# Cross-attention with residual, LayerNorm and a quantised gated feed-forward layer

A Trainium2 kernel in Tile, and a series of changes to it. Each change is traced through the code, then its result is given.

The 32 batches are handled as 16 pairs of 128 partitions, two pairs to a set and four pairs to a block. An opening section under `tc.manual_schedule()` runs attention for the first block while weights, zero points and scales are loaded; a loop of 118 rounds then interleaves `gate_up` and `down` of one block with `attention_steps` of the next. TensorE does the products into PSUM, ScalarE and VectorE evacuate and scale them, and GpSimd does the power, the softmax division and most of the integer subtraction on the weights. The attention parts live in the tiles of `place`, which every later set reuses, and the residual rows are written to `x1_dram`. Tile derives the semaphores from the traced order of accesses, `issue_after` adds ordering on one engine, and a flag from `check_bounds` selects a slow path under `tc.If`.

## The inputs

The reference program's inputs, by name, type and shape:

~~~text
x: float32 [32, 64, 512]
ctx_4096: float32 [32, 64, 512]
L0_xattn_Wq: float32 [64, 64]
L0_xattn_bq: float32 [64]
L0_xattn_Wk: float32 [64, 64]
L0_xattn_bk: float32 [64]
L0_xattn_Wv: float32 [64, 64]
L0_xattn_bv: float32 [64]
L0_xattn_Wo: float32 [64, 64]
L0_xattn_bo: float32 [64]
L0_ffn_gate_w: int32 [512, 1792]
L0_ffn_gate_z: int32 [4, 1792]
L0_ffn_gate_s: float32 [4, 1792]
L0_ffn_up_w: int32 [512, 1792]
L0_ffn_up_z: int32 [4, 1792]
L0_ffn_up_s: float32 [4, 1792]
L0_ffn_down_w: int32 [1792, 512]
L0_ffn_down_z: int32 [14, 512]
L0_ffn_down_s: float32 [14, 512]
~~~

## The kernel

This version passes the check below.

~~~python
from contextlib import ExitStack, contextmanager
import concourse.bass as bass
import concourse.tile as tile
from concourse import mybir
from concourse.bass import ts
from concourse.masks import make_identity
from concourse._compat import with_exitstack
F32 = mybir.dt.float32
F32R = mybir.dt.float32r
I32 = mybir.dt.int32
U8 = mybir.dt.uint8
BF16 = mybir.dt.bfloat16
AF = mybir.ActivationFunctionType
ALU = mybir.AluOpType
AX = mybir.AxisListType
EPS = 1e-5
N_MAX = 3840.0
S_MIN, S_MAX = 2.0**-40, 2.0**40
@with_exitstack
def kernel_body(
    ctx: ExitStack,
    tc: tile.TileContext,
    x: bass.AP,
    ctx_4096: bass.AP,
    Wq: bass.AP,
    bq: bass.AP,
    Wk: bass.AP,
    bk: bass.AP,
    Wv: bass.AP,
    bv: bass.AP,
    Wo: bass.AP,
    bo: bass.AP,
    gate_w: bass.AP,
    gate_z: bass.AP,
    gate_s: bass.AP,
    up_w: bass.AP,
    up_z: bass.AP,
    up_s: bass.AP,
    down_w: bass.AP,
    down_z: bass.AP,
    down_s: bass.AP,
    out: bass.AP,
):
    nc = tc.nc
    B, D, L = x.shape
    I = gate_w.shape[1]
    P = 128
    NH, HD = 8, L // 8
    KT = L // P
    FC = I // P
    LC = L // P
    NPAIR = B // 2
    PB = 4
    NBLK = NPAIR // PB
    TB = PB * P
    SET = 2
    SCALE = 1.0 / HD**0.5
    x_rows = x.rearrange("(n b) d l -> (b d) n l", b=2)
    c_rows = ctx_4096.rearrange("(n b) d l -> (b d) n l", b=2)
    o_rows = out.rearrange("(n b) d l -> (b d) n l", b=2)
    dram = ctx.enter_context(tc.tile_pool(name="dram", bufs=1, space=bass.MemoryType.DRAM))
    x1_dram = dram.tile([P, NPAIR, L], F32, name="x1_dram")
    z16_dram = dram.tile([2, FC * L], BF16, name="z16_dram")
    z8_dram = dram.tile([FC * L], U8, name="z8_dram")
    keep = ctx.enter_context(tc.tile_pool(name="keep", bufs=1))
    flag = keep.tile([1, 1], I32, tag="flag", name="flag")
    ident = keep.tile([P, P], F32, tag="ident", name="ident")
    nhalf = keep.tile([P, 1], F32, tag="nhalf", name="nhalf")
    small = ctx.enter_context(tc.tile_pool(name="small", bufs=2 * SET))
    def ln_stats(src: bass.AP, name: str):
        st = small.tile([P, nc.vector.BN_STATS_DIM], F32, tag="st", name=f"st_{name}")
        mv = small.tile([P, nc.vector.BN_AGGR_DIM], F32, tag="mv", name=f"mv_{name}")
        rs = small.tile([P, 1], F32, tag="rs", name=f"rs_{name}")
        nc.vector.bn_stats(st, src)
        nc.vector.bn_aggr(mv, st)
        nc.vector.tensor_scalar(rs, mv[:, 1:2], EPS, None, ALU.add)
        return mv, rs
    def ln_scale(rs: bass.AP):
        return nc.gpsimd.tensor_tensor(rs, rs, nhalf, ALU.pow).ins
    def ln_apply(dst: bass.AP, src: bass.AP, mv: bass.AP, rs: bass.AP):
        nc.vector.tensor_scalar(dst, src, mv[:, 0:1], rs, ALU.subtract, ALU.mult)
    rows = ctx.enter_context(tc.tile_pool(name="rows", bufs=1))
    with ExitStack() as fast:
        const = fast.enter_context(tc.tile_pool(name="const", bufs=1))
        att = fast.enter_context(tc.tile_pool(name="att", bufs=1))
        blk = fast.enter_context(tc.tile_pool(name="blk", bufs=2))
        zeros = fast.enter_context(tc.tile_pool(name="zeros", bufs=1))
        xs, hTh, hTl = {}, {}, {}
        newest = {}
        def load_rows(j: int, pairs: list = [range(SET)]):
            xs[j] = rows.tile([P, SET, L], F32, tag="x", name=f"x_{j}", bufs=3)
            for some in pairs:
                load_pairs(xs[j], x_rows, j, some)
        def last_rows(p: int) -> bass.AP:
            return xs[p // SET][:, p % SET, :]
        def load_pairs(dst: bass.AP, src: bass.AP, j: int, some: range):
            a, b = some.start, some.stop
            return nc.sync.dma_start(dst[:, a:b, :], src[:, j * SET + a : j * SET + b, :]).ins
        WARM = 2
        PARTS = ("c", "xn", "k_eT", "q_e", "v")
        def places(pool):
            return {n: pool.tile([P, SET, L], F32, tag=n, name=f"{n}_set") for n in PARTS}
        NS = KT * FC
        z_nat = const.tile([NS, 3, P], I32, tag="z_nat", name="z_nat")
        z_16 = const.tile([NS, 2, P], BF16, tag="z_16", name="z_16")
        z_8 = const.tile([NS, P], U8, tag="z_8", name="z_8")
        z_rows = z16_dram.rearrange("m (g i) -> m g i", g=KT)
        def zeros_to_dram():
            nc.gpsimd.tensor_copy(z_16, z_nat[:, 0:2, :])
            nc.gpsimd.tensor_copy(z_8, z_nat[:, 2, :])
            nc.sync.dma_start(z16_dram.rearrange("m (q i) -> q m i", i=P), z_16)
            nc.sync.dma_start(z8_dram.rearrange("(q i) -> q i", i=P), z_8)
        make_identity(nc, ident)
        nc.gpsimd.memset(nhalf, -0.5)
        ones = const.tile([P, P], F32, tag="ones", name="ones")
        nc.gpsimd.memset(ones, 1.0)
        bias = const.tile([P, 2 * D + 2], F32, tag="bias", name="bias")
        bqk = bias[:, : 2 * D].rearrange("p (m d) -> p m d", m=2)
        bvo = bias[:, 2 * D :]
        CW = 512
        FIRST = 256
        wide = [(0, FIRST)] + [(c, CW) for c in range(FIRST, I, CW)]
        w_T = const.tile([P, 4, D], F32, tag="w_T", name="w_T")
        WK, WV, WQ, WO = range(4)
        def projection_loads():
            w_nat = early.tile([D, 5, D], F32, tag="w_nat", name="w_nat")
            b_nat = early.tile([1, 6, D], F32, tag="b_nat", name="b_nat")
            for i, w in enumerate((Wk, Wv, Wq, Wo)):
                nc.scalar.dma_start(w_nat[:, i, :], w)
            for i, b in ((1, bk), (0, bq), (2, bv), (4, bo)):
                nc.gpsimd.dma_start(b_nat[:, i, :], b.unsqueeze(0))
            nc.gpsimd.tensor_copy(w_nat[:, 4, :], w_nat[:, 0, :])
            for i in (2, 4):
                nc.scalar.copy(b_nat[:, i + 1, :], b_nat[:, i, :])
            return w_nat, b_nat
        def projections(w_nat: bass.AP):
            pw = ps0.tile([P, 2, CW], F32, tag="s", name="pw")[:, 0, : 4 * D]
            for i in range(4):
                nc.tensor.transpose(pw[:, ts(i, D)], w_nat[:, i : i + 2, :], ident[:D, :D])
            yield
            nc.scalar.copy(w_T.rearrange("p m d -> p (m d)"), pw)
        def biases(b_nat: bass.AP):
            pb = ps0.tile([P, 2, CW], F32, tag="s", name="pb")
            nc.tensor.matmul(
                pb[:, 0, : 2 * D],
                ones[0:1, :],
                b_nat[:, 0:2, :].rearrange("o m d -> o (m d)"),
                start=True,
                stop=True,
            )
            for i in range(2):
                nc.tensor.matmul(
                    pb[:, 0, 2 * D + i : 2 * D + i + 1],
                    b_nat[:, 2 * i + 2 : 2 * i + 4, :].rearrange("o m d -> o (m d)"),
                    ones[0:1, 0:1],
                    start=True,
                    stop=True,
                )
            yield
            nc.scalar.copy(bias, pb[:, 0, : 2 * D + 2])
        def proj(m: int, b: int) -> bass.AP:
            return w_T[ts(b, D), (m - b) % 4, :]
        s_all = const.tile([P, 3, NS], F32, tag="s_all", name="s_all")
        d_last = const.tile([P, LC], F32, tag="d_last", name="d_last")
        s_q = const.tile([P, 2, NS - FC], F32, tag="s_q", name="s_q")
        def scale_loads():
            s_nat = early.tile([NS, 3, P], F32, tag="s_nat", name="s_nat")
            for m, s in enumerate((gate_s, up_s, down_s)):
                nc.sync.dma_start(s_nat[:, m, :], s.rearrange("g (c p) -> (g c) p", p=P))
            return s_nat
        def scales(s_nat: bass.AP):
            pS = ps0.tile([P, 2, CW], F32, tag="s", name="pS")[:, 0, : 3 * NS]
            pS = pS.rearrange("p (m n) -> p m n", m=3)
            for m in range(3):
                nc.tensor.transpose(pS[:, m, :], s_nat[:, m, :], ident[:NS, :NS])
            yield
            nc.scalar.copy(s_all, pS)
        def quotients():
            s_inv = early.tile([P, 2, NS - FC], F32, tag="s_inv", name="s_inv")
            later = s_all[:, 0:2, FC:]
            nc.vector.scalar_tensor_tensor(s_inv, later, 0.0, later, ALU.is_equal, ALU.add)
            nc.vector.reciprocal(s_inv, s_inv)
            nc.vector.tensor_tensor(s_q, s_all[:, 0:2, : NS - FC], s_inv, ALU.mult)
        def last_quotients():
            d_inv = const.tile([P, LC], F32, tag="d_inv", name="d_inv")
            last = s_all[:, 2, NS - LC :]
            nc.vector.scalar_tensor_tensor(d_inv, last, 0.0, last, ALU.is_equal, ALU.add)
            nc.vector.reciprocal(d_inv, d_inv)
            nc.vector.tensor_tensor(d_last, s_all[:, 2, NS - 2 * LC : NS - LC], d_inv, ALU.mult)
        def gu_scale(m: int, g: int, f: int) -> bass.AP:
            n = g * FC + f
            return (s_q if g < KT - 1 else s_all)[:, m, n : n + 1]
        def d_scale(f: int, l: int) -> bass.AP:
            return s_all[:, 2, f * LC + l : f * LC + l + 1]
        ng = const.tile([P, KT, I], F32R, tag="ng", name="ng")
        nu = const.tile([P, KT, I], F32R, tag="nu", name="nu")
        nd = const.tile([P, FC, L], F32R, tag="nd", name="nd")
        n_sum = []
        gate_rows = gate_w.rearrange("(g p) i -> p g i", p=P)
        up_rows = up_w.rearrange("(g p) i -> p g i", p=P)
        down_rows = down_w.rearrange("(f p) l -> p f l", p=P)
        def load_wide(w: bass.AP, src: bass.AP, at: int, n: int):
            newest["POOL"] = nc.gpsimd.dma_start(w[:, :, at : at + n], src[:, :, at : at + n]).ins
        def load_down(at: int, n: int):
            fs = slice(at // P, (at + n) // P)
            newest["POOL"] = nc.gpsimd.dma_start(nd[:, fs, :], down_rows[:, fs, :]).ins
        def load_weights(at: int, n: int):
            load_wide(ng, gate_rows, at, n)
            load_wide(nu, up_rows, at, n)
            load_down(at, n)
        def load_zeros(at: int, n: int, pool=zeros):
            z16 = pool.tile([P, 2, KT, n], BF16, tag="z16", name=f"z16_{at}")
            for m in range(2):
                nc.sync.dma_start(z16[:, m], z_rows[m, :, at : at + n].partition_broadcast(P))
            return z16
        def load_down_zeros(at: int, n: int):
            z8 = zeros.tile([P, KT, CW], U8, tag="z8", name=f"z8_{at}")[:, : n // P, :]
            zd = z8_dram[at // P * L : (at + n) // P * L]
            nc.sync.dma_start(z8.rearrange("p f l -> p (f l)"), zd.partition_broadcast(P))
            return z8
        def weight_steps():
            for at, n in wide:
                if early_zeros:
                    z16 = early_zeros.pop(0)
                else:
                    z16 = load_zeros(at, n)
                    yield
                pieces = [(m, g) for g in range(KT) for m in range(2)]
                for m, g in pieces if at else sorted(pieces):
                    piece = (ng, nu)[m][:, g, at : at + n]
                    nc.gpsimd.tensor_tensor(
                        piece, piece.bitcast(F32), z16[:, m, g, :], ALU.subtract
                    )
                    yield
        def down_steps():
            for at, n in wide:
                z8 = load_down_zeros(at, n)
                if at:
                    yield
                for i in range(n // P):
                    piece = nd[:, at // P + i, :]
                    nc.vector.tensor_tensor(piece, piece.bitcast(F32), z8[:, i, :], ALU.subtract)
                    yield
        def top_steps():
            acc = zeros.tile([P, 2, KT, CW], BF16, tag="z16", name="squares")
            square, total = acc[:, 0, 0:2, :], acc[:, 0, 2:4, :]
            square = square.rearrange("p a b -> p (a b)").bitcast(F32)
            total = total.rearrange("p a b -> p (a b)").bitcast(F32)
            nc.gpsimd.memset(total, 0.0)
            n_sum.append(total)
            pieces = [m[:, g, at : at + n] for at, n in wide for g in range(KT) for m in (ng, nu)]
            pieces += [nd[:, f, :] for f in range(FC)]
            for piece in pieces:
                n, piece = piece.shape[1], piece.bitcast(F32)
                nc.gpsimd.tensor_tensor(square[:, :n], piece, piece, ALU.mult)
                yield
                nc.gpsimd.tensor_tensor(total[:, :n], total[:, :n], square[:, :n], ALU.add)
                yield
        @contextmanager
        def in_one_piece(rush: bool = True):
            with tc.manual_schedule(engines={mybir.EngineType.PE}), ExitStack() as ahead:
                yield lambda: ahead.enter_context(tc.high_priority()) if rush else None
        class Attention:
            def __init__(self, p: int, n: int, place: dict, banks):
                self.p, self.n, self.banks = p, n, banks
                i = p % SET
                self.x = xs[p // SET][:, i : i + n, :]
                self.at = {k: v[:, i : i + n, :] for k, v in place.items()}
                self.name = f"{p}" if n == 1 else f"{p}to{p + n - 1}"
            def tile(self, name: str):
                return self.banks(f"{name}_{self.name}")
            def quarters(self, name: str):
                n = self.n * KT
                two = self.tile(name)[:, :, : n * D]
                all_quarters = [(c, b, h) for c in range(n) for b in range(2) for h in range(2)]
                return two.rearrange("p b (n d) -> p b n d", d=D), all_quarters
            def by_bank(self, part: str):
                flat = self.at[part].rearrange("p i l -> p (i l)")
                return flat.rearrange("p (b n d) -> p b n d", b=2, d=D)
            def by_head(self, part):
                src = self.at[part] if isinstance(part, str) else part
                flat = src.rearrange("p i l -> p (i l)")
                return flat.rearrange("p (n h d) -> p n h d", h=2, d=D)
            def in_order(self):
                return in_one_piece(self.n > 1)
            def stats(self):
                n = self.n
                st = small.tile(
                    [P, n, nc.vector.BN_STATS_DIM], F32, tag="st", name=f"st_{self.name}"
                )
                self.mv = small.tile(
                    [P, n, nc.vector.BN_AGGR_DIM], F32, tag="mv", name=f"mv_{self.name}"
                )
                self.rs = small.tile([P, n], F32, tag="rs", name=f"rs_{self.name}")
                for i in range(n):
                    nc.vector.bn_stats(st[:, i, :], self.x[:, i, :])
                    nc.vector.bn_aggr(self.mv[:, i, :], st[:, i, :])
                nc.vector.tensor_scalar(self.rs, self.mv[:, :, 1], EPS, None, ALU.add)
            def scale(self):
                by = nhalf.to_broadcast([P, self.n])
                newest["POOL"] = nc.gpsimd.tensor_tensor(self.rs, self.rs, by, ALU.pow).ins
            def apply(self):
                for i in range(self.n):
                    ln_apply(
                        self.at["xn"][:, i, :],
                        self.x[:, i, :],
                        self.mv[:, i, :],
                        self.rs[:, i : i + 1],
                    )
            stats2, scale2 = stats, scale
            def apply2(self):
                if not PB <= self.p < 2 * PB:
                    return self.apply()
                less = small.tile([P, self.n], F32, tag="less", name=f"less_{self.name}")
                nc.vector.scalar_tensor_tensor(
                    less, self.mv[:, :, 0], -1.0, self.rs, ALU.mult, ALU.mult
                )
                for i in range(self.n):
                    nc.scalar.activation(
                        self.at["xn"][:, i, :],
                        self.x[:, i, :],
                        AF.Identity,
                        bias=less[:, i : i + 1],
                        scale=self.rs[:, i : i + 1],
                    )
            def heads(self, part: str, m: int, name: str):
                pp, quarters = self.quarters(name)
                src = self.by_head(part)
                with self.in_order() as first_taken:
                    for c, b, h in quarters:
                        nc.tensor.matmul(
                            pp[ts(h, HD), b, c, :],
                            src[ts(b, D), c, h, :],
                            proj(m, b),
                            start=True,
                            stop=True,
                        )
                        first_taken()
                return pp
            def with_bias(self, part: str, pp: bass.AP, m: int):
                b = bqk[:, m, :].unsqueeze(1).unsqueeze(1).to_broadcast([P, 2, self.n * KT, D])
                nc.vector.tensor_tensor(self.by_bank(part), pp, b, ALU.add)
            def k(self):
                self.pk = self.heads("c", WK, "pk")
            def k_out(self):
                self.with_bias("k_eT", self.pk, 1)
            def q(self):
                self.pq = self.heads("xn", WQ, "pq")
            def q_out(self):
                self.with_bias("q_e", self.pq, 0)
            def v(self):
                self.pv, _ = self.quarters("pv")
                src = self.by_head("c")
                with self.in_order() as first_taken:
                    for i in range(self.n):
                        for h in range(2):
                            for b in range(2):
                                nc.tensor.matmul(
                                    self.pv[ts(h, D), b, ts(i, KT), :],
                                    proj(WV, b),
                                    src[ts(b, D), ts(i, KT), h, :],
                                    start=True,
                                    stop=True,
                                )
                                first_taken()
            def v_out(self):
                nc.scalar.activation(self.by_bank("v"), self.pv, AF.Identity, bias=bvo[:, 0:1])
            def scores(self):
                self.pss, quarters = self.quarters("pss")
                qT, kT = self.by_bank("q_e"), self.by_bank("k_eT")
                with self.in_order() as first_taken:
                    for c, b, h in quarters:
                        nc.tensor.matmul(
                            self.pss[ts(b, D), h, c, :],
                            qT[ts(h, HD), b, c, :],
                            kT[ts(h, HD), b, c, :],
                            start=True,
                            stop=True,
                        )
                        first_taken()
            def highest(self):
                n = self.n * KT
                self.mx = small.tile([P, 2, n], F32, tag="mx", name=f"mx_{self.name}")
                nc.vector.tensor_reduce(self.mx, self.pss, AX.X, ALU.max)
            def less(self):
                nc.vector.tensor_tensor(
                    self.by_head("q_e").rearrange("p n h e -> p h n e"),
                    self.pss,
                    self.mx.unsqueeze(3).to_broadcast([P, 2, self.n * KT, D]),
                    ALU.subtract,
                )
            def weights(self):
                flat = self.at["q_e"].rearrange("p i l -> p (i l)")
                return flat.rearrange("p (n e) -> p n e", e=D)
            def exp(self):
                e = self.weights()
                nc.scalar.activation(e, e, AF.Exp, scale=SCALE)
            def sums(self):
                self.sm = small.tile([P, self.n * NH], F32, tag="sm", name=f"sm_{self.name}")
                nc.vector.tensor_reduce(self.sm, self.weights(), AX.X, ALU.add)
                nc.vector.reciprocal(self.sm, self.sm)
            def divide(self):
                e = self.weights()
                by = self.sm.unsqueeze(2).to_broadcast([P, self.n * NH, D])
                newest["POOL"] = nc.gpsimd.tensor_tensor(e, e, by, ALU.mult).ins
            def turn(self):
                self.pe, quarters = self.quarters("pe")
                e = self.by_head("q_e")
                with self.in_order() as first_taken:
                    for c, b, h in quarters:
                        nc.tensor.matmul(
                            self.pe[ts(h, D), b, c, :],
                            e[ts(b, D), c, h, :],
                            proj(WO, b),
                            start=True,
                            stop=True,
                        )
                        first_taken()
            def turn_out(self):
                nc.scalar.copy(self.by_bank("k_eT"), self.pe)
            def weigh(self):
                self.po, quarters = self.quarters("po")
                eT, vv = self.by_bank("k_eT"), self.by_bank("v")
                with self.in_order() as first_taken:
                    for c, b, h in quarters:
                        nc.tensor.matmul(
                            self.po[ts(b, D), h, c, :],
                            eT[ts(h, D), b, c, :],
                            vv[ts(h, D), b, c, :],
                            start=True,
                            stop=True,
                        )
                        first_taken()
            def residual(self):
                x_heads = self.by_head(self.x)
                for h in range(2):
                    x_h = x_heads[:, :, h, :]
                    nc.vector.scalar_tensor_tensor(
                        x_h, self.po[:, h, :, :], bvo[:, 1:2], x_h, ALU.add, ALU.add
                    )
                nc.sync.dma_start(x1_dram[:, self.p : self.p + self.n, :], self.x)
            def flip(self):
                two = self.tile("ph")[:, : self.n, :]
                self.ph = two.rearrange("p i (c d) -> p c i d", d=P)
                for i in range(self.n):
                    for c in range(KT):
                        nc.tensor.transpose(
                            self.ph[:, c, i, :], self.at["xn"][:, i, ts(c, P)], ident
                        )
            def warm(self):
                idle = self.tile("idle")
                for _ in range(WARM):
                    nc.tensor.matmul(
                        idle[:, 0, : 2 * P], ident, self.x[:, 0, : 2 * P], start=True, stop=True
                    )
            def columns(self, h: dict):
                t, i = divmod(self.p, PB)
                cols = h[t][:, :, i * P : (i + self.n) * P]
                return cols.rearrange("p c (i d) -> p c i d", d=P)
            def high(self):
                nc.scalar.copy(self.columns(hTh), self.ph)
            def low(self):
                hi = self.columns(hTh).bitcast(F32)
                ins = nc.vector.tensor_tensor(self.columns(hTl), self.ph, hi, ALU.subtract)
                newest["DVE"] = ins.ins
        def make_block(t: int):
            hTh[t] = blk.tile([P, KT, TB], F32R, tag="hTh", name=f"hTh_{t}")
            hTl[t] = blk.tile([P, KT, TB], F32R, tag="hTl", name=f"hTl_{t}")
        ROUND_STEPS = """
            0.stats | 0.scale 0.k 0.k_out | 0.v 0.v_out 0.apply | 0.q 0.q_out 1.context |
            0.scores 0.highest | 0.less 0.exp | 0.sums 0.divide | | 1.stats |
            1.scale 0.turn 0.turn_out | 0.weigh 0.residual | 0.stats2 | 0.scale2 |
            0.apply2 3.rows | 0.flip 0.high 0.low | 1.k 1.k_out | 1.v 1.v_out 1.apply |
            1.q 1.q_out 2.context | 1.scores 1.highest | 1.less 1.exp | 1.sums 1.divide | |
            1.turn 1.turn_out | 1.weigh 1.residual | 1.stats2 1.scale2 | 1.apply2 4.rows |
            1.flip 1.high 1.low | |
        """
        FINISH_AT = 7, 11
        def load_context(j: int):
            newest["SP"] = load_pairs(place["c"], c_rows, j, range(SET))
        def attention_steps(t: int):
            make_block(t)
            sets = {}
            for steps in ROUND_STEPS.split("|"):
                for step in steps.split():
                    i, what = int(step[0]), step[2:]
                    j = t * PB // SET + i
                    if j * SET >= NPAIR:
                        continue
                    if what == "context":
                        load_context(j)
                    elif what == "rows":
                        load_rows(j)
                    else:
                        if j not in sets:
                            sets[j] = Attention(j * SET, SET, place, two_banks)
                        with ExitStack() as behind:
                            if what == "stats":
                                behind.enter_context(tc.issue_after(newest["DVE"]))
                            getattr(sets[j], what)()
                yield
        h_hi, h_lo, y_sb, pd_two = {}, {}, {}, {}
        LAST = NBLK - 1, FC - 1
        def gate_up(t: int, f: int):
            hi, lo = hTh[t], hTl[t]
            name = f"{t}_{f}"
            pg = ps_gu.tile([P, TB], F32, tag="gu", name=f"pg_{name}")
            pu = ps_gu.tile([P, TB], F32, tag="gu", name=f"pu_{name}")
            for g in range(KT):
                for m, acc, w in ((0, pg, ng), (1, pu, nu)):
                    for half in (hi, lo):
                        nc.tensor.matmul(
                            acc,
                            w[:, g, ts(f, P)],
                            half[:, g, :],
                            start=(g == 0 and half is hi),
                            stop=(g == KT - 1 and half is lo),
                            skip_group_check=True,
                        )
                    by = gu_scale(m, g, f)
                    if g < KT - 1:
                        nc.scalar.activation(acc, acc, AF.Copy, scale=by)
                    elif m == 0:
                        g_sb = hid.tile([P, TB], F32, tag="g", name=f"g_{name}", bufs=2)
                        nc.scalar.activation(g_sb, acc, AF.Silu, scale=by)
                    else:
                        h_sb = hid.tile([P, TB], F32, tag="h", name=f"h_{name}", bufs=2)
                        ins = nc.vector.scalar_tensor_tensor(
                            h_sb, acc, by, g_sb, ALU.mult, ALU.mult
                        )
                        newest["DVE"] = ins.ins
                        hh = hid.tile([P, TB], F32R, tag="hh", name=f"hh_{name}")
                        hl = hid.tile([P, TB], F32R, tag="hl", name=f"hl_{name}")
                        if (t, f) == LAST:
                            nc.scalar.copy(hh, h_sb)
                            nc.vector.tensor_tensor(hl, h_sb, hh.bitcast(F32), ALU.subtract)
                        else:
                            nc.gpsimd.tensor_copy(hh, h_sb)
                            ins = nc.gpsimd.tensor_tensor(hl, h_sb, hh.bitcast(F32), ALU.subtract)
                            newest["POOL"] = ins.ins
                        h_hi[t, f], h_lo[t, f] = hh, hl
                yield
        def down(t: int, f: int):
            for l in range(LC):
                if f == 0:
                    y_sb[t, l] = hid.tile([P, TB], F32, tag="y", name=f"y_{t}_{l}", bufs=2 * LC)
                y = y_sb[t, l]
                if (t, f) == LAST:
                    pd = pd_two[l]
                else:
                    ps, tag = (ps_gu, "gu") if (t, f + 1) == LAST and l >= 2 else (ps_d, "d")
                    pd = ps.tile([P, TB], F32, tag=tag, name=f"pd_{t}_{f}_{l}")
                w = nd[:, f, ts(l, P)]
                nc.tensor.matmul(
                    pd, w, h_hi[t, f], start=(t, f) != LAST, stop=False, skip_group_check=True
                )
                nc.tensor.matmul(pd, w, h_lo[t, f], start=False, stop=True, skip_group_check=True)
                by = d_scale(f, l)
                if (t, f + 1) == LAST:
                    pd_two[l] = pd
                    nc.scalar.activation(pd, pd, AF.Copy, scale=d_last[:, l : l + 1])
                elif (t, f) == (0, 0):
                    nc.vector.tensor_scalar(y, pd, by, None, ALU.mult)
                elif f == 0:
                    nc.scalar.activation(y, pd, AF.Copy, scale=by)
                else:
                    ins = nc.vector.scalar_tensor_tensor(y, pd, by, y, ALU.mult, ALU.add)
                    newest["DVE"] = ins.ins
                yield
        def finish(t: int):
            for a in range(0, PB, SET):
                p = t * PB + a
                r = rows.tile([P, SET, L], F32, tag="r", name=f"r_{p}")
                nc.sync.dma_start(r, x1_dram[:, p : p + SET, :])
                yield
                py = two_banks(f"py_{p}")
                with in_one_piece() as first_taken:
                    for i in range(SET):
                        for l in range(LC):
                            nc.tensor.transpose(
                                py[:, i, ts(l, P)], y_sb[t, l][:, ts(a + i, P)], ident
                            )
                            first_taken()
                nc.vector.tensor_tensor(r, py, r, ALU.add)
                nc.sync.dma_start(o_rows[:, p : p + SET, :], r)
                yield
        def finish_last():
            t = NBLK - 1
            py = [ps_gu.tile([P, CW], F32, tag="gu", name=f"py_last_{i}") for i in range(2)]
            two = two_banks("py_last")
            py += [two[:, 0, :], two[:, 1, :]]
            for l in range(LC):
                for i in range(PB):
                    nc.tensor.transpose(py[i][:, ts(l, P)], y_sb[t, l][:, ts(i, P)], ident)
            for i in range(PB):
                r = last_rows(t * PB + i)
                nc.vector.tensor_tensor(r, py[i], r, ALU.add)
        def check_bounds():
            ok = const.tile([P, 3], F32, tag="ok", name="ok")
            s_abs = const.tile([P, 3 * NS], F32, tag="s_abs", name="s_abs")
            s_2d = s_all.rearrange("p m n -> p (m n)")
            nc.vector.tensor_scalar(s_abs, s_2d, -1.0, None, ALU.mult)
            nc.vector.tensor_tensor(s_abs, s_abs, s_2d, ALU.max)
            s_ok = const.tile([P, 3 * NS], BF16, tag="s_ok", name="s_ok")
            nc.vector.tensor_scalar(s_ok, s_abs, S_MIN, None, ALU.is_ge)
            nc.vector.tensor_scalar(s_abs, s_abs, S_MAX, None, ALU.is_le)
            nc.vector.tensor_tensor(s_ok, s_ok, s_abs, ALU.mult)
            nc.vector.memset(ok, 1.0)
            nc.vector.tensor_reduce(ok[:, 0:1], s_ok, AX.X, ALU.min)
            top = const.tile([P, 1], F32, tag="top", name="top")
            nc.vector.tensor_reduce(top, n_sum[0], AX.X, ALU.max)
            nc.vector.tensor_scalar(ok[:, 1:2], top, N_MAX**2, None, ALU.is_le)
            z_ok = const.tile([NS, 3, P], BF16, tag="z_ok", name="z_ok")
            nc.vector.tensor_tensor(z_ok[:, 0:2, :], z_nat[:, 0:2, :], z_16, ALU.is_equal)
            nc.vector.tensor_tensor(z_ok[:, 2, :], z_nat[:, 2, :], z_8, ALU.is_equal)
            nc.vector.tensor_reduce(
                ok[:NS, 2:3], z_ok.rearrange("p m n -> p (m n)"), AX.X, ALU.min
            )
            nc.vector.tensor_reduce(top, ok, AX.X, ALU.min)
            yield
            p_ok = two_banks("p_ok")[0:1, 0, 0:1]
            nc.tensor.matmul(p_ok, top, ones[:, 0:1], start=True, stop=True)
            nc.vector.tensor_scalar(flag, p_ok, float(P), None, ALU.not_equal)
        def advance(steps, n: int = 1):
            for _ in range(n):
                next(steps, None)
        def chain(*gens):
            for g in gens:
                yield from g
        START = """
            0.stats 0.scale 0.apply 1.stats projections 1.scale biases
            projections_out 1.apply 2.stats 0.k biases_out 2.scale 3.stats 0.q 1.q
            0.k_out 3.scale 0.q_out 1.k zeros 1.q_out 0.scores 1.k_out 2.k 3.apply
            1.scores broadcast 0.highest 2.apply 2.k_out 0.less 0.v 1.highest 0.exp
            2.q 1.less 0.v_out 3.q 0.sums 1.exp 2.v 2.q_out 0.divide 3.k gate
            2.v_out 1.sums 2.scores 3.q_out 1.divide 3.k_out 1.v 2.highest 3.scores
            1.v_out 2.less 1.turn 3.highest 2.exp 0.turn up rows 3.less 1.turn_out
            2.sums 3.exp 1.weigh 0.turn_out 3.sums 2.divide 3.v 1.residual 1.stats2
            3.divide integers integers integers integers 0.weigh 3.v_out 2.turn
            0.residual 0.stats2 1.scale2 more_gate integers 3.turn more 2.turn_out
            2.weigh 3.turn_out 1.apply2 0.scale2 integers integers scales 2.residual
            2.stats2 3.weigh scales_out 1.flip 2.warm 3.residual 3.stats2 3.warm
            3.warm 2.scale2 integers 1.high 0.apply2 3.scale2 more_up 2.apply2
            0.flip 1.low 2.flip 3.apply2 0.high quotients 3.flip 3.warm 2.high 0.low
            3.high 2.low 3.low
        """
        place = places(att)
        with (
            tc.tile_pool(name="early", bufs=1) as early,
            tc.tile_pool(name="att0", bufs=1) as att0,
            tc.tile_pool(name="ps0", bufs=4, space=bass.MemoryType.PSUM) as ps0,
            tc.manual_schedule(),
        ):
            w_nat, b_nat = projection_loads()
            at_first = [place, places(att0)]
            for j in range(PB // SET):
                load_rows(j, [])
            for p in range(PB):
                j, i = divmod(p, SET)
                load_pairs(xs[j], x_rows, j, range(i, i + 1))
                load_pairs(at_first[j]["c"], c_rows, j, range(i, i + 1))
            for m, z in enumerate((gate_z, up_z, down_z)):
                nc.sync.dma_start(z_nat[:, m, :], z.rearrange("g (c p) -> (g c) p", p=P))
            s_nat = scale_loads()
            make_block(0)
            def first_banks(name: str):
                return ps0.tile([P, 2, CW], F32, tag="s", name=name)
            early_zeros, weights = [], weight_steps()
            @contextmanager
            def behind_products():
                traced = nc.cur_bb.bb.instructions
                last = next(i for i in reversed(traced) if i.engine == mybir.EngineType.PE)
                n = len(traced)
                yield
                first = traced[n]
                tc.add_manual_dep(
                    first,
                    last.name,
                    mybir.DependencyInfo(
                        mybir.DependencyClass.Sync, mybir.DependencyReason.DATA
                    ),
                    reason="behind products",
                )
            pairs = [Attention(p, 1, at_first[p // SET], first_banks) for p in range(PB)]
            halves = {}
            for step in START.split():
                if step[0].isdigit():
                    getattr(pairs[int(step[0])], step[2:])()
                elif step == "zeros":
                    zeros_to_dram()
                elif step == "broadcast":
                    with behind_products():
                        early_zeros.append(load_zeros(*wide[0], early))
                elif step == "gate":
                    with behind_products():
                        load_wide(ng, gate_rows, *wide[0])
                elif step == "up":
                    with behind_products():
                        load_wide(nu, up_rows, *wide[0])
                elif step == "rows":
                    with behind_products():
                        load_rows(PB // SET)
                elif step == "more":
                    with behind_products():
                        early_zeros.append(load_zeros(*wide[1]))
                elif step == "more_gate":
                    load_wide(ng, gate_rows, *wide[1])
                elif step == "more_up":
                    load_wide(nu, up_rows, *wide[1])
                    load_down(0, wide[1][0] + wide[1][1])
                elif step == "integers":
                    next(weights)
                elif step == "quotients":
                    quotients()
                elif step.endswith("_out"):
                    next(halves[step[:-4]], None)
                else:
                    halves[step] = {
                        "projections": lambda: projections(w_nat),
                        "biases": lambda: biases(b_nat),
                        "scales": lambda: scales(s_nat),
                    }[step]()
                    next(halves[step])
        load_context(PB // SET)
        for j in range(PB // SET + 1, 2 * PB // SET + 1):
            load_rows(j)
        hid = fast.enter_context(tc.tile_pool(name="hid", bufs=3))
        ps_gu = fast.enter_context(tc.tile_pool(name="ps_gu", bufs=4, space=bass.MemoryType.PSUM))
        ps_d = fast.enter_context(tc.tile_pool(name="ps_d", bufs=2, space=bass.MemoryType.PSUM))
        ps_at = fast.enter_context(tc.tile_pool(name="ps_at", bufs=1, space=bass.MemoryType.PSUM))
        def two_banks(name: str):
            return ps_at.tile([P, 2, CW], F32, tag="at", name=name)
        def gu_chain(first: int):
            for n in range(first, NBLK * FC, 2):
                yield from gate_up(*divmod(n, FC))
        def d_chain():
            for n in range(NBLK * FC):
                yield from down(*divmod(n, FC))
        lanes = [gu_chain(0), gu_chain(1)]
        downs = d_chain()
        attend, finishing, tops = iter(()), iter(()), top_steps()
        ROUNDS = 2 * FC
        LAG = 6
        done = object()
        LOADS_AT = 5, 9
        WEIGHTS_AT = {0: 2, 1: 2, 2: 2, 3: 2, 6: 1, 8: 1, 9: 2, 10: 1, 11: 2, 12: 1, 13: 1}
        WEIGHTS_AT |= {14: 1, 15: 2, 16: 2, 17: 1, 18: 2, 19: 1}
        DOWN_AT = [4, 5, 6, 14, 22] + [2 * f + 3 for f in range(2, FC)]
        down_weights = down_steps()
        bounds = check_bounds()
        BOUNDS_AT = 3 * ROUNDS + FC + LC
        LAST_OUT = (NBLK - 1) * ROUNDS + FINISH_AT[1] + 2
        with ExitStack():
            for r in range(NBLK * ROUNDS + LAG):
                t, k = divmod(r, ROUNDS)
                if k == 0:
                    attend = attention_steps(t + 1) if t + 1 < NBLK else iter(())
                if k == LAG and t > 0:
                    finishing = finish(t - 1)
                next(lanes[0], done)
                advance(attend)
                if r >= LAG:
                    advance(downs)
                if r >= 2:
                    next(lanes[1], done)
                with ExitStack() as behind:
                    for ins in newest.values():
                        behind.enter_context(tc.issue_after(ins))
                    if r in LOADS_AT:
                        load_weights(*wide[LOADS_AT.index(r) + 2])
                    if r in DOWN_AT:
                        advance(down_weights)
                    if r < ROUNDS:
                        advance(weights, WEIGHTS_AT.get(r, 0))
                    else:
                        advance(tops, 1 + (r % 4 == 3))
                    if k in FINISH_AT or k + 2 in FINISH_AT or r == LAST_OUT:
                        advance(finishing)
                if r >= LAG:
                    advance(downs)
                if r == ROUNDS:
                    with tc.issue_after(newest["DVE"]):
                        last_quotients()
                if r == NBLK * ROUNDS:
                    traced = list(nc.cur_bb.bb.instructions)
                    for engine in nc.engines:
                        last = next(i for i in reversed(traced) if i.engine == engine)
                        with tc.issue_after(last):
                            tc.mark_branch_hint_location("other", "LikelyTaken", [engine])
                if r in (BOUNDS_AT, BOUNDS_AT + 4):
                    with tc.issue_after(newest["DVE"]):
                        next(bounds, None)
        n_traced = len(nc.cur_bb.bb.instructions)
        other = nc.values_load(flag, min_val=0, max_val=1)
        with ExitStack() as behind:
            for ins in nc.cur_bb.bb.instructions[n_traced:]:
                if ins.engine == mybir.EngineType.DVE:
                    behind.enter_context(tc.issue_after(ins))
            finish_last()
    with tc.If(other != 0, label="other"), ExitStack() as slow:
        const = slow.enter_context(tc.tile_pool(name="f_const", bufs=1))
        work = slow.enter_context(tc.tile_pool(name="f_work", bufs=2))
        ps = slow.enter_context(
            tc.tile_pool(name="f_ps", bufs=2, space=bass.MemoryType.PSUM)
        )
        wg = const.tile([P, KT, I], F32, tag="wg", name="f_wg")
        wu = const.tile([P, KT, I], F32, tag="wu", name="f_wu")
        wd = const.tile([P, FC, L], F32, tag="wd", name="f_wd")
        def dequantise(dst: bass.AP, w: bass.AP, z: bass.AP, s: bass.AP, n: int, name: str):
            w_sb = work.tile([P, CW], I32, tag="w", name=f"f_w_{name}")
            z_sb = work.tile([P, CW], I32, tag="z", name=f"f_z_{name}")
            s_sb = work.tile([P, CW], F32, tag="s", name=f"f_s_{name}")
            nc.sync.dma_start(w_sb[:, :n], w)
            nc.sync.dma_start(z_sb[:, :n], z.partition_broadcast(P))
            nc.sync.dma_start(s_sb[:, :n], s.partition_broadcast(P))
            nc.vector.tensor_tensor(dst, w_sb[:, :n], z_sb[:, :n], ALU.subtract)
            nc.vector.tensor_tensor(dst, dst, s_sb[:, :n], ALU.mult)
        for at, n in wide:
            c = slice(at, at + n)
            for g in range(KT):
                dequantise(wg[:, g, c], gate_w[ts(g, P), c], gate_z[g, c], gate_s[g, c], n, f"g{g}{at}")
                dequantise(wu[:, g, c], up_w[ts(g, P), c], up_z[g, c], up_s[g, c], n, f"u{g}{at}")
        for f in range(FC):
            dequantise(wd[:, f, :], down_w[ts(f, P), :], down_z[f, :], down_s[f, :], L, f"d{f}")
        for p in range(NPAIR):
            xp = work.tile([P, L], F32, tag="x", name=f"f_x_{p}")
            nc.sync.dma_start(xp, x1_dram[:, p, :])
            xn = work.tile([P, L], F32, tag="xn", name=f"f_xn_{p}")
            mv, rs = ln_stats(xp, f"s{p}")
            ln_scale(rs)
            ln_apply(xn, xp, mv, rs)
            ph = ps.tile([P, KT, P], F32, tag="ph", name=f"f_ph_{p}")
            for c in range(KT):
                nc.tensor.transpose(ph[:, c, :], xn[:, ts(c, P)], ident)
            hT = work.tile([P, KT, P], F32, tag="hT", name=f"f_hT_{p}")
            nc.scalar.copy(hT, ph)
            h_sb = work.tile([P, FC, P], F32, tag="h", name=f"f_h_{p}")
            for f in range(FC):
                pg = ps.tile([P, 2, P], F32, tag="gu", name=f"f_gu_{p}_{f}")
                for m, w in enumerate((wg, wu)):
                    for k in range(KT):
                        nc.tensor.matmul(
                            pg[:, m, :], w[:, k, ts(f, P)], hT[:, k, :], start=(k == 0), stop=(k == KT - 1)
                        )
                g_sb = work.tile([P, P], F32, tag="g", name=f"f_g_{p}_{f}")
                nc.scalar.activation(g_sb, pg[:, 0, :], AF.Silu)
                nc.vector.tensor_tensor(h_sb[:, f, :], g_sb, pg[:, 1, :], ALU.mult)
            pd = ps.tile([P, L], F32, tag="pd", name=f"f_pd_{p}")
            for f in range(FC):
                nc.tensor.matmul(pd, h_sb[:, f, :], wd[:, f, :], start=(f == 0), stop=(f == FC - 1))
            nc.vector.tensor_tensor(xp, pd, xp, ALU.add)
            nc.sync.dma_start(o_rows[:, p, :] if p < NPAIR - PB else last_rows(p), xp)
    for p in range(NPAIR - PB, NPAIR):
        (nc.scalar if p % 2 else nc.sync).dma_start(o_rows[:, p, :], last_rows(p))
_INS = [
    "x",
    "ctx_4096",
    "L0_xattn_Wq",
    "L0_xattn_bq",
    "L0_xattn_Wk",
    "L0_xattn_bk",
    "L0_xattn_Wv",
    "L0_xattn_bv",
    "L0_xattn_Wo",
    "L0_xattn_bo",
    "L0_ffn_gate_w",
    "L0_ffn_gate_z",
    "L0_ffn_gate_s",
    "L0_ffn_up_w",
    "L0_ffn_up_z",
    "L0_ffn_up_s",
    "L0_ffn_down_w",
    "L0_ffn_down_z",
    "L0_ffn_down_s",
]
_OUTS = [((32, 64, 512), "float32")]
def kernel(**inputs):
    import numpy as _np
    import concourse.bacc as _bacc
    import concourse.tile as _tile
    from concourse import mybir as _mybir
    from concourse.bass_utils import run_bass_kernel_spmd as _run
    nc = _bacc.Bacc("TRN2", target_bir_lowering=False, num_devices=1)
    arrays, args = {}, []
    for name in _INS:
        a = _np.ascontiguousarray(inputs[name])
        arrays[f"in_{name}_dram"] = a
        args.append(
            nc.dram_tensor(
                f"in_{name}_dram", a.shape, _mybir.dt.from_np(a.dtype), kind="ExternalInput"
            ).ap()
        )
    for i, (shape, dtype) in enumerate(_OUTS):
        dt = _mybir.dt.from_np(_np.dtype(dtype))
        args.append(nc.dram_tensor(f"out_{i}_dram", shape, dt, kind="ExternalOutput").ap())
    with _tile.TileContext(nc) as tc:
        kernel_body(tc, *args)
    r = _run(nc, [arrays], core_ids=[0])
    got = tuple(r.results[0][f"out_{i}_dram"] for i in range(len(_OUTS)))
    return got[0]
~~~

## The check

Each version is built for the chip and then run in the instruction-level simulator with its race detector on. The run must end, and the outputs must be finite and agree with the reference within bounds. A version can fail by a data race (a PSUM bank conflict among them), a semaphore race, a deadlock, NaN or inf, wrong values, a read of memory that it has not written, or a refusal by the build. The simulator fills memory that was never written with NaN and refuses most reads of bytes that still belong to an earlier tile. Tile gives a tile its slot at its first write; tiles of one tag take their slots in the order in which the code first writes them, while other ready work may be reordered; a deadlock over slots is found when the kernel is built.

## Change 1, to the kernel above

~~~diff
--- before.py
+++ after.py
@@ -721,7 +721,6 @@
                         "scales": lambda: scales(s_nat),
                     }[step]()
                     next(halves[step])
-        load_context(PB // SET)
         for j in range(PB // SET + 1, 2 * PB // SET + 1):
             load_rows(j)
         hid = fast.enter_context(tc.tile_pool(name="hid", bufs=3))
~~~

The change deletes the call `load_context(PB // SET)` that stood between the opening section and the round loop. Two things are to be checked: whether `place["c"]` holds the context rows of the third set when `0.k` and `0.v` of the first `attention_steps` read it, and whether every use of `newest` in the loop finds the entries it needs without an earlier `newest["SP"]`.

`place = places(att)` is made once, so `place["c"]` is one tile for every set of the round loop. The opening section fills it through `load_pairs(at_first[j]["c"], c_rows, j, range(i, i + 1))` with `j` 0, which brings in pairs 0 and 1; set 1 goes to `places(att0)`. In `attention_steps(1)` the line `j = t * PB // SET + i` gives 2 for the steps marked 0. The context loads in that call are `1.context`, with `j` 3, and `2.context`, with `j` 4, and both stand after `0.k` and `0.v`. Those two steps read the context of pairs 0 and 1 on behalf of pairs 4 and 5.

`newest["DVE"]` is set by the `low` steps of `START` and `newest["POOL"]` by `scale`. The key `"SP"` is reached only through `newest.values()`, so no lookup fails.

The stale bytes are written, finite and part of the same tile, so nothing stops the read. Batches 8 to 11 attend to the context of batches 0 to 3, and their outputs are wrong.

Verdict: it gives wrong values.

Result: the version gave wrong values.

~~~text
output 0 (32, 64, 512): relative error 1.071e-01 (under 2e-2 is asked for); farthest at (9, 62, 116): -3.237377643585205 for -0.6369614601135254
~~~

## Change 2, to the kernel above

~~~diff
--- before.py
+++ after.py
@@ -307,10 +307,8 @@
                         self.mv[:, i, :],
                         self.rs[:, i : i + 1],
                     )
-            stats2, scale2 = stats, scale
-            def apply2(self):
-                if not PB <= self.p < 2 * PB:
-                    return self.apply()
+            stats2, scale2, apply2 = stats, scale, apply
+            def apply_act(self):
                 less = small.tile([P, self.n], F32, tag="less", name=f"less_{self.name}")
                 nc.vector.scalar_tensor_tensor(
                     less, self.mv[:, :, 0], -1.0, self.rs, ALU.mult, ALU.mult
@@ -323,6 +321,7 @@
                         bias=less[:, i : i + 1],
                         scale=self.rs[:, i : i + 1],
                     )
+            apply2_act = apply_act
             def heads(self, part: str, m: int, name: str):
                 pp, quarters = self.quarters(name)
                 src = self.by_head(part)
@@ -466,14 +465,33 @@
         def make_block(t: int):
             hTh[t] = blk.tile([P, KT, TB], F32R, tag="hTh", name=f"hTh_{t}")
             hTl[t] = blk.tile([P, KT, TB], F32R, tag="hTl", name=f"hTl_{t}")
-        ROUND_STEPS = """
-            0.stats | 0.scale 0.k 0.k_out | 0.v 0.v_out 0.apply | 0.q 0.q_out 1.context |
-            0.scores 0.highest | 0.less 0.exp | 0.sums 0.divide | | 1.stats |
-            1.scale 0.turn 0.turn_out | 0.weigh 0.residual | 0.stats2 | 0.scale2 |
-            0.apply2 3.rows | 0.flip 0.high 0.low | 1.k 1.k_out | 1.v 1.v_out 1.apply |
-            1.q 1.q_out 2.context | 1.scores 1.highest | 1.less 1.exp | 1.sums 1.divide | |
-            1.turn 1.turn_out | 1.weigh 1.residual | 1.stats2 1.scale2 | 1.apply2 4.rows |
-            1.flip 1.high 1.low | |
+        STEPS = {}
+        STEPS[1] = """
+            0.stats 0.k 0.scale 0.apply_act 0.k_out | 0.q 0.q_out 0.scores |  |  |
+             | 0.v 0.v_out 0.highest 0.less 0.exp 0.sums | 0.divide |  |
+            1.context 0.turn 0.turn_out 0.weigh | 1.stats |  | 0.residual 1.scale 0.stats2 |
+            0.scale2 0.apply2_act 0.flip |  |  | 0.high 1.v 1.v_out 1.k 1.apply 1.k_out 1.q 3.rows 1.q_out 1.scores |
+            0.low 2.context 1.highest 1.less |  |  |  |
+            1.exp | 1.sums 1.divide |  | 1.turn 1.turn_out 1.weigh 1.residual 1.stats2 1.scale2 |
+            1.apply2 1.flip 4.rows | 1.high |  | 1.low
+        """
+        STEPS[2] = """
+            0.stats 0.scale 0.apply_act |  | 0.k 0.k_out 0.v 0.v_out | 0.q 1.context |
+            0.q_out 0.scores |  | 0.highest 0.less 0.exp 0.sums | 0.divide |
+             | 1.stats 0.turn 0.turn_out |  | 0.weigh 0.residual 1.scale 0.stats2 |
+            0.scale2 0.apply2 0.flip 3.rows 1.k | 0.high 0.low | 1.apply |  |
+            1.k_out 1.v 1.q 1.q_out |  | 2.context 1.v_out 1.scores 1.highest 1.less |  |
+            1.exp 1.sums 1.divide |  | 1.turn 1.turn_out | 1.weigh |
+             | 1.residual 1.stats2 1.scale2 |  | 1.apply2_act 4.rows 1.flip 1.high 1.low
+        """
+        STEPS[3] = """
+            0.stats 0.scale 0.v | 0.k 0.k_out 0.v_out 0.apply_act 0.q 0.q_out | 1.context 0.scores |  |
+             | 0.highest 0.less | 0.exp 0.sums 0.divide | 0.turn |
+            1.stats 0.turn_out 1.scale |  | 0.weigh 0.residual 0.stats2 |  |
+            0.scale2 | 1.k 0.apply2_act | 0.flip | 3.rows 1.apply_act 1.k_out 1.v 1.v_out 1.q 2.context 0.high |
+            0.low 1.q_out |  | 1.scores 1.highest 1.less 1.exp | 1.sums |
+             | 1.divide |  | 1.turn 1.turn_out 1.weigh |
+            1.residual 1.stats2 1.scale2 1.apply2 4.rows |  | 1.flip 1.high 1.low |
         """
         FINISH_AT = 7, 11
         def load_context(j: int):
@@ -481,7 +499,7 @@
         def attention_steps(t: int):
             make_block(t)
             sets = {}
-            for steps in ROUND_STEPS.split("|"):
+            for steps in STEPS[t].split("|"):
                 for step in steps.split():
                     i, what = int(step[0]), step[2:]
                     j = t * PB // SET + i
@@ -710,6 +728,8 @@
                     load_down(0, wide[1][0] + wide[1][1])
                 elif step == "integers":
                     next(weights)
+                elif step == "context":
+                    load_context(PB // SET)
                 elif step == "quotients":
                     quotients()
                 elif step.endswith("_out"):
@@ -721,7 +741,6 @@
                         "scales": lambda: scales(s_nat),
                     }[step]()
                     next(halves[step])
-        load_context(PB // SET)
         for j in range(PB // SET + 1, 2 * PB // SET + 1):
             load_rows(j)
         hid = fast.enter_context(tc.tile_pool(name="hid", bufs=3))
@@ -742,10 +761,9 @@
         ROUNDS = 2 * FC
         LAG = 6
         done = object()
-        LOADS_AT = 5, 9
-        WEIGHTS_AT = {0: 2, 1: 2, 2: 2, 3: 2, 6: 1, 8: 1, 9: 2, 10: 1, 11: 2, 12: 1, 13: 1}
-        WEIGHTS_AT |= {14: 1, 15: 2, 16: 2, 17: 1, 18: 2, 19: 1}
-        DOWN_AT = [4, 5, 6, 14, 22] + [2 * f + 3 for f in range(2, FC)]
+        LOADS_AT = 1, 11
+        WEIGHTS_AT = {0: 1, 1: 2, 2: 3, 3: 1, 4: 1, 6: 1, 8: 3, 9: 1, 10: 2, 12: 2, 13: 2, 15: 1, 16: 2, 17: 3, 18: 1}
+        DOWN_AT = [3, 5, 6, 7, 10, 12, 14, 15, 16, 17, 20, 21, 24, 25, 27, 28, 29]
         down_weights = down_steps()
         bounds = check_bounds()
         BOUNDS_AT = 3 * ROUNDS + FC + LC
~~~

The change gives each call of `attention_steps` its own step list, splits out `apply_act`, retimes the weight work, and replaces the fixed `load_context(PB // SET)` call with a `context` step. Two things are to be checked: whether `place["c"]` holds the third set's context when `STEPS[1]` reads it, and whether each piece of `ng`, `nu` and `nd` is subtracted before `gate_up` or `down` reads it.

The new branch `elif step == "context"` is the one caller of `load_context(PB // SET)`, and the string `START` that feeds it holds no step `context`. `place["c"]` therefore still holds set 0, pairs 0 and 1, when the rounds begin. `STEPS[1]` runs `0.k` in its first part and `0.v` in its sixth, both with `j` 2. Its own context loads come later, `1.context` with `j` 3 in the ninth part and `2.context` with `j` 4. Pairs 4 and 5 use the context of pairs 0 and 1.

`wide` has four pieces, and `FC` is 14. Eight `integers` steps cover columns 0 to 255, and `WEIGHTS_AT` sums to 26, which is 8 + 9 + 9. The later pieces end in rounds 4, 12 and 18; their first reads are in rounds 4, 12 and 20, with 7, 6 and 8 slices ready where 2 are needed. `nd` slice `f` is read from round 6 + 2`f`; slices 10 and 11 are subtracted in rounds 25 and 27. These hold.

The stale context is finite, so batches 8 to 11 come out wrong.

Verdict: it gives wrong values.

Result: the version gave wrong values.

~~~text
output 0 (32, 64, 512): relative error 1.071e-01 (under 2e-2 is asked for); farthest at (9, 62, 116): -3.237377405166626 for -0.6369614601135254
~~~

## Change 3, to the kernel above

~~~diff
--- before.py
+++ after.py
@@ -295,9 +295,9 @@
                 for i in range(n):
                     nc.vector.bn_stats(st[:, i, :], self.x[:, i, :])
                     nc.vector.bn_aggr(self.mv[:, i, :], st[:, i, :])
-                nc.vector.tensor_scalar(self.rs, self.mv[:, :, 1], EPS, None, ALU.add)
             def scale(self):
                 by = nhalf.to_broadcast([P, self.n])
+                nc.gpsimd.tensor_scalar(self.rs, self.mv[:, :, 1], EPS, None, ALU.add)
                 newest["POOL"] = nc.gpsimd.tensor_tensor(self.rs, self.rs, by, ALU.pow).ins
             def apply(self):
                 for i in range(self.n):
@@ -311,10 +311,25 @@
             def apply2(self):
                 if not PB <= self.p < 2 * PB:
                     return self.apply()
-                less = small.tile([P, self.n], F32, tag="less", name=f"less_{self.name}")
-                nc.vector.scalar_tensor_tensor(
-                    less, self.mv[:, :, 0], -1.0, self.rs, ALU.mult, ALU.mult
-                )
+                self.less_by(nc.vector)
+                self.apply_act()
+            def less_by(self, engine):
+                self.lm = small.tile([P, self.n], F32, tag="less", name=f"less_{self.name}")
+                for i in range(self.n):
+                    engine.tensor_scalar(
+                        self.lm[:, i : i + 1],
+                        self.mv[:, i, 0:1],
+                        self.rs[:, i : i + 1],
+                        -1.0,
+                        ALU.mult,
+                        ALU.mult,
+                    )
+            def scale_act(self):
+                self.scale()
+                self.less_by(nc.gpsimd)
+            scale2_act = scale_act
+            def apply_act(self):
+                less = self.lm
                 for i in range(self.n):
                     nc.scalar.activation(
                         self.at["xn"][:, i, :],
~~~

The change moves the `EPS` addition from `stats` to GpSimd in `scale`, computes the activation bias column by column in `less_by`, and adds `scale_act` and `apply_act`. Two things are to be checked: whether `self.rs`, now first written in `scale`, gets its slot and the summed variance before the `pow`, and whether every column of `self.lm` holds the negated mean times final `self.rs` before `apply_act`.

`self.rs` is still declared in `stats`, in tag `rs` of `small` with four slots, and its first write is now the GpSimd `tensor_scalar` in `scale`. `START` writes the tiles in the order 0, 1, 2, 3, then `1.scale2`, `0.scale2`, `2.scale2`, `3.scale2`. All four `apply` steps precede `1.scale2`, so each reused slot waits on a read already traced. In the rounds at most two `rs` tiles are live at once. `mv[:, :, 1]` comes from `bn_aggr`, which Tile orders before the addition, and the addition before the `pow` that reads `self.rs`. Both operands lie in SBUF, which GpSimd can reach.

`less_by` loops `i` over `range(self.n)`, two columns for the sets at `p` 4 and 6, and computes the mean times `self.rs[:, i : i + 1]` times -1.0. The `scale2` step stands before `apply2` in `ROUND_STEPS`, so `self.rs` is final. `apply_act` is called right after `less_by(nc.vector)`, and each activation reads a column that is written. For other pairs `apply2` returns `self.apply()`; `scale_act` is in no step list.

Verdict: it passes the check.

Result: the version passed the check.
